# Neighbourhood softmax reworked: the maximum subtraction and the exponential sums move onto the tensor engine, and the projection and score schedule around them is rearranged

A Trainium2 kernel in raw Bass, reviewed for correctness before it was run.

## The reference

~~~python
import numpy as np
import jax
import jax.numpy as jnp
def _softmax(x, axis=-1):
    return jax.nn.softmax(x, axis=axis)
def _gelu(x):
    return jax.nn.gelu(x, approximate=True)
def _silu(x):
    return jax.nn.silu(x)
def _sigmoid(x):
    return jax.nn.sigmoid(x)
def _layernorm(x, axis=-1, eps=1e-05):
    m = jnp.mean(x, axis=axis, keepdims=True)
    v = jnp.var(x, axis=axis, keepdims=True)
    return (x - m) / jnp.sqrt(v + eps)
def _scatter_add(tgt, idx, src, axis=0):
    return tgt.at[idx].add(src)
def _segment_sum(src, seg, n):
    return jax.ops.segment_sum(src, seg, n)
kernel_name = 'mk_conv_preact_d2_conv_nchw512_r4_0ec2b3'
def setup_inputs(seed: int=0):
    np.random.seed(seed)
    _w = jnp.asarray
    def _rec_inputs():
        import jax
        import jax.numpy as jnp
        _gk = jax.random.key(seed)
        x = -0.0003929 + 0.9999 * jax.random.normal(jax.random.fold_in(_gk, 1), (8, 128, 16, 16), jnp.float32)
        return x
    x = _rec_inputs()
    def _L0_conv_setup():
        import jax, jax.numpy as jnp
        import numpy as np
        KERNEL = 3
        DILATIONS = (1, 2, 4, 8)
        NUM_HEADS = 8
        def _unfold3x3(x, dil):
            B, d, H, W = x.shape
            p = dil * (KERNEL - 1) // 2
            xp = jnp.pad(x, ((0, 0), (0, 0), (p, p), (p, p)))
            patches = [xp[:, :, i * dil:i * dil + H, j * dil:j * dil + W] for i in range(KERNEL) for j in range(KERNEL)]
            return jnp.stack(patches, axis=2)
        def _dilate_attention(q, k, v, dil, heads):
            B, d, H, W = q.shape
            hd = d // heads
            scale = hd ** (-0.5)
            N = H * W
            kk = KERNEL * KERNEL
            qh = q.reshape(B, heads, hd, N)
            kp = _unfold3x3(k, dil).reshape(B, heads, hd, kk, N)
            vp = _unfold3x3(v, dil).reshape(B, heads, hd, kk, N)
            attn = jnp.einsum('bhdn,bhdkn->bhnk', qh, kp) * scale
            attn = jax.nn.softmax(attn, axis=-1)
            out = jnp.einsum('bhnk,bhdkn->bnhd', attn, vp)
            return out.reshape(B, H, W, d)
        key = jax.random.key(seed)
        k1, k2, k3 = jax.random.split(key, 3)
        dim = 128
        B, H, W = (8, 16, 16)
        x = jax.random.normal(k1, (B, dim, H, W), dtype=jnp.float32)
        w_qkv = jax.random.normal(k2, (3 * dim, dim), dtype=jnp.float32) * dim ** (-0.5)
        w_gate = jax.random.normal(k3, (len(DILATIONS), dim), dtype=jnp.float32) * dim ** (-0.5)
        b_gate = jnp.zeros((len(DILATIONS),), dtype=jnp.float32)
        return {'x': x, 'w_qkv': w_qkv, 'w_gate': w_gate, 'b_gate': b_gate}
    _L0_conv_all = _L0_conv_setup()
    _L0_conv_in = {k: v for k, v in _L0_conv_all.items() if k in ('w_qkv', 'w_gate', 'b_gate')}
    del _L0_conv_all
    def _L1_conv_setup():
        import jax, jax.numpy as jnp
        import numpy as np
        INC = 128
        OUC = 128
        DIM_1H = 32
        NUM_HS = INC // DIM_1H
        key = jax.random.key(seed)
        k1, k2, k3, k4, k5 = jax.random.split(key, 5)
        embedx = jax.random.normal(k1, (16, INC, 16, 16), dtype=jnp.float32)
        W_qkv = jax.random.normal(k2, (OUC, INC), dtype=jnp.float32) * INC ** (-0.5)
        b_qkv = jax.random.normal(k3, (OUC,), dtype=jnp.float32) * 0.02
        W_proj = jax.random.normal(k4, (OUC, INC), dtype=jnp.float32) * INC ** (-0.5)
        b_proj = jax.random.normal(k5, (OUC,), dtype=jnp.float32) * 0.02
        return {'embedx': embedx, 'W_qkv': W_qkv, 'b_qkv': b_qkv, 'W_proj': W_proj, 'b_proj': b_proj}
    _L1_conv_all = _L1_conv_setup()
    _L1_conv_in = {k: v for k, v in _L1_conv_all.items() if k in ('W_qkv', 'b_qkv', 'W_proj', 'b_proj')}
    del _L1_conv_all
    return {'x': x, 'L0_conv_w_qkv': _L0_conv_in['w_qkv'], 'L0_conv_w_gate': _L0_conv_in['w_gate'], 'L0_conv_b_gate': _L0_conv_in['b_gate'], 'L1_conv_W_qkv': _L1_conv_in['W_qkv'], 'L1_conv_b_qkv': _L1_conv_in['b_qkv'], 'L1_conv_W_proj': _L1_conv_in['W_proj'], 'L1_conv_b_proj': _L1_conv_in['b_proj']}
def reference(x, L0_conv_w_qkv, L0_conv_w_gate, L0_conv_b_gate, L1_conv_W_qkv, L1_conv_b_qkv, L1_conv_W_proj, L1_conv_b_proj):
    import jax
    import jax.numpy as jnp
    def _L0_conv_ref(x, w_qkv, w_gate, b_gate):
        import jax, jax.numpy as jnp
        import numpy as np
        KERNEL = 3
        DILATIONS = (1, 2, 4, 8)
        NUM_HEADS = 8
        def _unfold3x3(x, dil):
            B, d, H, W = x.shape
            p = dil * (KERNEL - 1) // 2
            xp = jnp.pad(x, ((0, 0), (0, 0), (p, p), (p, p)))
            patches = [xp[:, :, i * dil:i * dil + H, j * dil:j * dil + W] for i in range(KERNEL) for j in range(KERNEL)]
            return jnp.stack(patches, axis=2)
        def _dilate_attention(q, k, v, dil, heads):
            B, d, H, W = q.shape
            hd = d // heads
            scale = hd ** (-0.5)
            N = H * W
            kk = KERNEL * KERNEL
            qh = q.reshape(B, heads, hd, N)
            kp = _unfold3x3(k, dil).reshape(B, heads, hd, kk, N)
            vp = _unfold3x3(v, dil).reshape(B, heads, hd, kk, N)
            attn = jnp.einsum('bhdn,bhdkn->bhnk', qh, kp) * scale
            attn = jax.nn.softmax(attn, axis=-1)
            out = jnp.einsum('bhnk,bhdkn->bnhd', attn, vp)
            return out.reshape(B, H, W, d)
        B, C, H, W = x.shape
        nd = len(DILATIONS)
        bd = C // nd
        hpb = NUM_HEADS // nd
        qkv = jnp.einsum('bchw,oc->bohw', x, w_qkv)
        qkv = qkv.reshape(B, 3, nd, bd, H, W)
        outs = []
        for i, dil in enumerate(DILATIONS):
            q, k, v = (qkv[:, 0, i], qkv[:, 1, i], qkv[:, 2, i])
            o = _dilate_attention(q, k, v, dil, hpb)
            outs.append(jnp.transpose(o, (0, 3, 1, 2)))
        pooled = x.mean(axis=(2, 3))
        gate = jax.nn.softmax(pooled @ w_gate.T + b_gate, axis=-1)
        out = jnp.concatenate([outs[i] * gate[:, i][:, None, None, None] for i in range(nd)], axis=1)
        return out
    def _L1_conv_ref(embedx, W_qkv, b_qkv, W_proj, b_proj):
        import jax, jax.numpy as jnp
        import numpy as np
        INC = 128
        OUC = 128
        DIM_1H = 32
        NUM_HS = INC // DIM_1H
        b, c, h, w = embedx.shape
        hw = h * w
        p = jnp.einsum('oc,bchw->bohw', W_qkv, embedx) + b_qkv[None, :, None, None]
        ph = p.reshape(b, NUM_HS, DIM_1H, hw)
        q = ph
        k = ph
        v = ph
        scale = hw ** (-0.5)
        att = jnp.einsum('bhdn,bhen->bhde', q, k) * scale
        att = jax.nn.softmax(att, axis=-1)
        out = jnp.einsum('bhde,bhen->bhdn', att, v).reshape(b, c, h, w)
        out = jnp.einsum('oc,bchw->bohw', W_proj, out) + b_proj[None, :, None, None]
        return out
    def _gn(v, G=32, eps=1e-05):
        B_, C_, H_, W_ = v.shape
        g = v.reshape(B_, G, C_ // G, H_, W_)
        m = jnp.mean(g, axis=(2, 3, 4), keepdims=True)
        s = jnp.var(g, axis=(2, 3, 4), keepdims=True)
        return ((g - m) / jnp.sqrt(s + eps)).reshape(v.shape)
    def _ln_c(v, eps=1e-06):
        m = jnp.mean(v, axis=1, keepdims=True)
        s = jnp.var(v, axis=1, keepdims=True)
        return (v - m) / jnp.sqrt(s + eps)
    def _ln_t(v, eps=1e-05):
        m = jnp.mean(v, axis=-1, keepdims=True)
        s = jnp.var(v, axis=-1, keepdims=True)
        return (v - m) / jnp.sqrt(s + eps)
    def _to_tokens(v):
        B_, C_, H_, W_ = v.shape
        return v.reshape(B_, C_, H_ * W_).transpose(0, 2, 1)
    def _from_tokens(t, like):
        B_, C_, H_, W_ = like.shape
        return t.transpose(0, 2, 1).reshape(B_, C_, H_, W_)
    x = x + _L0_conv_ref(_gn(x), L0_conv_w_qkv, L0_conv_w_gate, L0_conv_b_gate)
    x = x + _L1_conv_ref(_gn(x), L1_conv_W_qkv, L1_conv_b_qkv, L1_conv_W_proj, L1_conv_b_proj)
    return x
_drawn_inputs = setup_inputs
def setup_inputs(seed=0):
    import zlib
    import numpy as np
    out = dict(_drawn_inputs(seed))
    spreads = {'L0_conv_b_gate': (0.0, 0.543)}
    factors = {'L0_conv_w_gate': 8.0, 'L1_conv_b_qkv': 4.119, 'L1_conv_b_proj': 3.984}
    for name, (base, spread) in spreads.items():
        noise = np.random.default_rng([zlib.crc32(name.encode()), seed]).standard_normal(out[name].shape)
        drawn = base * np.exp(spread * noise) if base else spread * noise
        out[name] = jnp.asarray(drawn.astype(out[name].dtype))
    for name, factor in factors.items():
        out[name] = (out[name] * factor).astype(out[name].dtype)
    return out
~~~

## The kernel before

This version passed the check below.

Parts that the change does not touch are left out, as marked.

~~~python
from contextlib import ExitStack
import concourse.bass as bass
from concourse import mybir
P = 128
B, H, W = 8, 16, 16
N = H * W
DIL = (1, 2, 4, 8)
ND = len(DIL)
CD = P // ND
HEADS = 2
HD = CD // HEADS
KK = 9
PHASES = 2
SLOTS = B // PHASES
QP = N // 4
QR = H // 4
GC = 4
H1 = 4
HD1 = P // H1
PAD = [d if d < 4 else 0 for d in DIL]
ROWS = [H + 2 * p for p in PAD]
EPS = 1e-5
SCALE0 = float(HD) ** -0.5
SCALE1 = float(N) ** -0.5
CENTRE_FIRST = (1, 0, 2)
GB = 2
GROUPS = B // GB
NORM_ON_ACT = (4, 6, 1, 3, 5, 7)
NORM_ON_DVE = (2, 3)
POOL_SUMS = (ND, 2)
RSQRT_AFTER = ((1, 0, 4), (1, 1, 0))
F32 = mybir.dt.float32
ALU = mybir.AluOpType
ACT = mybir.ActivationFunctionType
AX = mybir.AxisListType
W_QKV, W_GATE, W_1T, W_PT, W_B1, W_BP, W_BG, W_END = 0, 384, 388, 516, 644, 645, 646, 650
C_ID, C_GRP, C_RED, C_BLK, C_DIL, C_END = 0, 128, 256, 384, 512, 516
def columns(d, ci):
    co = (ci - 1) * d
    return max(0, -co), min(W, W - co), co
def pieces(s):
    d = DIL[s]
    if PAD[s]:
        return [(3, 0, 1, 0, 0, 0, d, H)]
    return [(1, 1, 0, 0, 0, 0, 0, H), (2, 0, 2, d, -d, 0, d, H - d)]
def row_offsets(s, j):
    if PAD[s]:
        return 0, 3
    return (0 if QR * j >= DIL[s] else 1), (3 if QR * j + DIL[s] < H else 2)
def additions(s):
    pairs = [(3 * ci + 1, 3 * ci + ri) for ci, ri in ((1, 0), (0, 0), (1, 2), (0, 2), (2, 0))]
    pairs += [(4, 1), (7, 8), (4, 7)]
    after = [None, None, 0, 1, None, 3, 4, 6]
    return [(t, a, f) for (t, a), f in zip(pairs, after)]
ADDS = len(additions(0))
ADD_NEEDS = (1, 2, 2, 2, 3, 3, 3, 3)
def valid_rows(s, ri):
# ... lines 58 to 60 left out
    return max(0, -ro), min(H, H - ro)
def view(t, offset, dims, p0=0, parts=P):
    step = t[:].ap[0][0]
    return bass.AP(t, p0 * step + offset, [[step, parts]] + [list(x) for x in dims if x[1] > 1])
def build(nc, x, wpack, consts, selc, out):
    with ExitStack() as ctx:
        def sb(name, shape, dtype=F32):
            return ctx.enter_context(nc.sbuf_tensor(name, shape, dtype))
        def sem(name):
            return ctx.enter_context(nc.semaphore(name))
        xt = sb("xt", [P, B, N])
        xn = sb("xn", [P, B, N])
        wp = sb("wp", [P, W_END])
        cs = sb("cs", [P, C_END])
        sel = sb("sel", [P, 2, ND, P])
        q = sb("q", [P, ND, PHASES, N])
        k = [sb(f"k{s}", [P, PHASES, ROWS[s], W]) for s in range(ND)]
        v = [sb(f"v{s}", [P, PHASES, ROWS[s], W]) for s in range(ND)]
        qk = [sb(f"qk{s}", [P, KK, N]) for s in range(ND)]
        pv = [sb(f"pv{s}", [P, KK, N]) for s in range(ND)]
        acc = sb("acc", [P, PHASES, ND, N])
        shifted = sb("shifted", [P, KK, QP])
        expd = sb("expd", [P, KK, QP])
        prob = sb("prob", [P, PHASES, KK, QP])
        smax = sb("smax", [P, QP])
        ssum = sb("ssum", [P, QP])
        srec = sb("srec", [P, QP])
        sums = sb("sums", [P, B, 2])
        sums1 = sb("sums1", [P, B, 2])
        gst = sb("gst", [P, B, 2])
        gsq = sb("gsq", [P, B])
        gvar = sb("gvar", [P, B])
        mhalf = sb("mhalf", [P, B])
        rstd = sb("rstd", [P, B])
        nbias = sb("nbias", [P, B])
        warm = sb("warm", [P, 1])
        pooled = sb("pooled", [P, B])
        pexp = sb("pexp", [P, PHASES, P])
# ... lines 99 to 122 left out
        ps = ctx.enter_context(nc.psum_tensor("ps", [P, 8, 512], F32))
        SC = (4, 6)
        ST = 7
        PROJ_BANKS = (0, 1, 2, 3, 6)
        IDLE_BANK = 5
        BANK = (4, 6, 0, 2)
        Q_IN_PSUM = [(0, s, PHASES - 1) for s in range(2, ND)]
# ... lines 130 to 147 left out
        xn_ready = sem("xn_ready")
        xn_act_ready = sem("xn_act_ready")
        pexp_ready = sem("pexp_ready")
        glog_ready = sem("glog_ready")
        gate_ready = sem("gate_ready")
        gshift_ready = sem("gshift_ready")
        gexp_ready = sem("gexp_ready")
        proj_ready = sem("proj_ready")
        proj_copied = sem("proj_copied")
        q_ready = sem("q_ready")
        qk_ready = sem("qk_ready")
        scores_ready = sem("scores_ready")
        shift_ready = sem("shift_ready")
        exp_ready = sem("exp_ready")
        prob_ready = sem("prob_ready")
        spread_ready = sem("spread_ready")
        pv_ready = sem("pv_ready")
        added = sem("added")
        dve_added = sem("dve_added")
        restored = sem("restored")
        xn1_act_ready = sem("xn1_act_ready")
        xn1_ready = sem("xn1_ready")
        pT_ready = sem("pT_ready")
        pT_copied = sem("pT_copied")
        att_ready = sem("att_ready")
        ashift_ready = sem("ashift_ready")
        aexp_ready = sem("aexp_ready")
# ... lines 175 to 192 left out
        def of_phase(ph):
            return slice(ph, B, PHASES)
        def operands(ph, s, n, target, slot):
            ci, ri = divmod(slot, 3)
            c0, c1, _ = columns(DIL[s], ci)
# ... lines 198 to 221 left out
        def _(pool):
# ... lines 223 to 225 left out
            for s in range(ND):
                if PAD[s]:
                    for t in (k[s], v[s]):
                        for r in (0, PAD[s] + H):
                            last = nc.gpsimd.memset(t[:, :, r:r + PAD[s], :], 0.0)
            last.then_inc(halo_zeroed, 1)
            pool_done = [0]
            def link(ins):
                pool_done[0] += 1
                ins.then_inc(pool_settled, 1)
# ... lines 236 to 260 left out
            for ph in range(PHASES):
                for s in range(POOL_SUMS[ph]):
                    for n, (target, slot, after) in enumerate(additions(s)):
# ... lines 264 to 268 left out
                        o, a, b = operands(ph, s, n, target, slot)
                        nc.gpsimd.tensor_tensor(o, a, b, ALU.add).then_inc(added, 1)
                        if (ph, s, n) in RSQRT_AFTER:
                            g = RSQRT_AFTER.index((ph, s, n))
# ... lines 273 to 277 left out
        def _(act):
            act.dma_start(cs[:, C_GRP:C_GRP + P], consts[:, C_GRP:C_GRP + P]).then_inc(grp_loaded, 16)
            act.wait_ge(cells_set, 1)
            nc.scalar.activation(warm[:], mhalf[:, 0:1], ACT.Exp)
# ... lines 282 to 287 left out
            def load_consts():
                act.dma_start(cs[:, C_ID:C_ID + P], consts[:, C_ID:C_ID + P]).then_inc(c_loaded, 16)
                act.dma_start(cs[:, C_RED:C_END], consts[:, C_RED:C_END]).then_inc(c_loaded, 16)
            def first_norm(b):
                act.wait_ge(nbias_ready, b % PHASES + 1)
                nc.scalar.activation(xn[:, b, :], xt[:, b, :], ACT.Identity, bias=nbias[:, b:b + 1],
                                     scale=rstd[:, b:b + 1]).then_inc(xn_act_ready, 1)
            def copy_tile(n):
                kind, s, ph = tiles[n]
                if n == 0:
                    act.wait_ge(halo_zeroed, 1)
                act.wait_ge(proj_ready, n + 1)
                src = ps[:, PROJ_BANKS[n % len(PROJ_BANKS)], 0:N]
                if kind == 0:
                    nc.scalar.copy(q[:, s, ph, :], src).then_inc(proj_copied, 1)
                else:
                    dst = (k, v)[kind - 1][s][:, ph, PAD[s]:PAD[s] + H, :]
                    nc.scalar.copy(dst, src.rearrange("p (r c) -> p r c", c=W)).then_inc(proj_copied, 1)
            def gate_exp():
                act.wait_ge(gshift_ready, 1)
                nc.scalar.activation(gex[:], gsh[:], ACT.Exp).then_inc(gexp_ready, 1)
            def softmax_exp(ph):
                act.wait_ge(shift_ready, ph + 1)
                if ph:
                    act.wait_ge(prob_ready, ph)
                nc.scalar.activation(expd[:], shifted[:], ACT.Exp, scale=SCALE0).then_inc(exp_ready, 1)
            def squares(g):
                for i in range(GB):
                    b = batch(g, i)
                    act.wait_ge(sum_ready, B + GB * g + i + 1)
                    nc.scalar.activation(pT[:, g, 2 * i:2 * i + 2, :].rearrange("p t n -> p (t n)"), x1[:, b, :],
                                         ACT.Square, accum_out=sums1[:, b, 1:2]).then_inc(square_ready, 1)
            def norm(g, i):
                act.wait_ge(nbias_ready, PHASES + g + 1)
                b = batch(g, i)
                nc.scalar.activation(xn1[:, g, i, :], x1[:, b, :], ACT.Identity, bias=nbias[:, b:b + 1],
                                     scale=rstd[:, b:b + 1]).then_inc(xn1_act_ready, 1)
            def copy_projection(g, i):
                act.wait_ge(p1_ready, GB * g + i + 1)
                nc.scalar.activation(p1[:, g, i, :], ps[:, BANK[g] + i, 0:N], ACT.Identity,
                                     bias=wp[:, W_B1:W_B1 + 1]).then_inc(p1_copied, 1)
            def copy_pT(g, i):
                act.wait_ge(pT_ready, GB * g + i + 1)
                nc.scalar.copy(pT[:, g, 2 * i:2 * i + 2, :].rearrange("p a n -> p (a n)"),
                               ps[:, BANK[g] + i, 0:N]).then_inc(pT_copied, 1)
            def attention_exp(g):
                act.wait_ge(ashift_ready, g + 1)
                nc.scalar.activation(aex[:, g], ash[:, g], ACT.Exp, scale=SCALE1).then_inc(aexp_ready, 1)
            def copy_fused(g, i):
                act.wait_ge(mT_ready, GB * g + i + 1)
                nc.scalar.copy(mT[:, g, i, :], ps[:, BANK[g] + i, 0:P]).then_inc(mT_copied, 1)
            for n in range(8):
                square_sum(n)
# ... lines 341 to 343 left out
                copy_tile(n)
            first_norm(1)
            first_norm(3)
            copy_tile(4)
            load_consts()
            copy_tile(5)
            copy_tile(6)
            first_norm(5)
            first_norm(7)
            for n in range(7, 11):
                copy_tile(n)
            gate_exp()
            for n in range(11, 18):
                copy_tile(n)
            softmax_exp(0)
            for n in range(18, len(tiles)):
                copy_tile(n)
            softmax_exp(1)
            squares(0)
            squares(1)
            for i in range(2):
                norm(0, i)
            for i in range(2):
                norm(1, i)
            for i in range(2):
                copy_projection(0, i)
            copy_projection(1, 0)
            for i in range(2):
# ... lines 372 to 398 left out
        def _(dve):
            settled = [0]
            def link(ins):
                settled[0] += 1
                ins.then_inc(dve_settled, 1)
                dve.wait_ge(dve_settled, settled[0])
            link(nc.vector.memset(signs[:, 0:1], -1.0))
            link(nc.vector.memset(signs[:, 1:2], 1.0))
# ... lines 407 to 409 left out
            def norm_variance(n, bs, bank):
                dve.wait_ge(gstats_ready, n + 1)
                count = len(range(B)[bs])
                link(nc.vector.tensor_tensor(gst[:, bs, :], ps[:, bank, 0:2 * count].rearrange("p (b t) -> p b t", t=2),
                                             view(signs, 0, [[0, count], [1, 2]]), ALU.mult))
                link(nc.vector.tensor_tensor(gsq[:, bs], gst[:, bs, 0], gst[:, bs, 0], ALU.mult))
                nc.vector.scalar_tensor_tensor(out=gvar[:, bs], in0=gst[:, bs, 1], scalar=EPS, in1=gsq[:, bs],
                                               op0=ALU.add, op1=ALU.subtract).then_inc(var_ready, 1)
            def norm_bias(n, bs):
                dve.wait_ge(rstd_ready, n + 1)
                nc.vector.tensor_tensor(nbias[:, bs], gst[:, bs, 0], rstd[:, bs], ALU.mult).then_inc(nbias_ready, 1)
            def first_variance(ph):
                norm_variance(ph, of_phase(ph), ST)
# ... lines 423 to 428 left out
            def channel_sum(n):
                ph, j = divmod(n, SLOTS)
                b = PHASES * j + ph
                dve.wait_ge(x_loaded[n // 2], 16)
                nc.vector.tensor_reduce(sums[:, b, 0:1], xt[:, b, :], AX.X, ALU.add).then_inc(sum_ready, 1)
            def first_norm(b):
                dve.wait_ge(nbias_ready, b % PHASES + 1)
                nc.vector.tensor_scalar(xn[:, b, :], xt[:, b, :], rstd[:, b:b + 1], nbias[:, b:b + 1],
                                        ALU.mult, ALU.add).then_inc(xn_ready, 1)
            def gate_shift():
                dve.wait_ge(glog_ready, 1)
                link(nc.vector.tensor_tensor(glog[:], ps[:, ST, 32:32 + PHASES * ND].rearrange("p (h s) -> p h s", s=ND),
                                             view(wp, W_BG, [[0, PHASES], [1, ND]]), ALU.add))
                link(nc.vector.tensor_reduce(gmax[:], glog[:], AX.X, ALU.max))
                nc.vector.tensor_tensor(gsh[:], glog[:], view(gmax, 0, [[1, PHASES], [0, ND]]),
                                        ALU.subtract).then_inc(gshift_ready, 1)
            def multiply_qk(ph, s, ci):
                if ci == 0:
                    dve.wait_ge(proj_copied, tiles.index((1, s, ph)) + 1)
                if ph and ci == 0:
                    dve.wait_ge(scores_ready, s + 1)
                in_psum = (0, s, ph) in Q_IN_PSUM
                if in_psum and ci == 0:
                    dve.wait_ge(q_ready, len(Q_IN_PSUM))
                c0, c1, co = columns(DIL[s], ci)
                for n, ri, dri, r0, dr, a0, da, rows in pieces(s):
                    o = view(qk[s], (3 * ci + ri) * N + r0 * W + c0, [[dri * N + dr * W, n], [W, rows], [1, c1 - c0]])
                    a = view(ps if in_psum else q, (q_columns(s) if in_psum else (s * PHASES + ph) * N) + r0 * W + c0,
                             [[dr * W, n], [W, rows], [1, c1 - c0]])
                    b = view(k[s], (ph * ROWS[s] + a0) * W + c0 + co, [[da * W, n], [W, rows], [1, c1 - c0]])
                    last = nc.vector.tensor_tensor(o, a, b, ALU.mult)
                if ci == 2:
                    last.then_inc(qk_ready, 1)
            def softmax_shift(ph):
                dve.wait_ge(scores_ready, ND * (ph + 1))
                link(nc.vector.tensor_reduce(smax[:], view(ps, 512 * SC[ph], [[1, QP], [256, 3], [QP, 3]]), AX.XY, ALU.max))
                if ph:
                    dve.wait_ge(exp_ready, ph)
                nc.vector.tensor_tensor(shifted[:].rearrange("p (c r) n -> p c r n", r=3),
                                        view(ps, 512 * SC[ph], [[256, 3], [QP, 3], [1, QP]]),
                                        view(smax, 0, [[0, 3], [0, 3], [1, QP]]), ALU.subtract).then_inc(shift_ready, 1)
            def softmax_divide(ph):
                dve.wait_ge(exp_ready, ph + 1)
                link(nc.vector.tensor_reduce(ssum[:], view(expd, 0, [[1, QP], [QP, KK]]), AX.X, ALU.add))
                link(nc.vector.reciprocal(srec[:], ssum[:]))
                dve.wait_ge(gate_ready, 1)
                nc.vector.scalar_tensor_tensor(out=prob[:, ph, :, :], in0=expd[:], scalar=gate[:, ph:ph + 1],
                                               in1=view(srec, 0, [[0, KK], [1, QP]]), op0=ALU.mult, op1=ALU.mult
                                               ).then_inc(prob_ready, 1)
            def multiply_pv(ph, s, chunk):
                ci = CENTRE_FIRST[chunk]
                c = 12 * ph + 3 * s + chunk
                if chunk == 0:
                    dve.wait_ge(proj_copied, tiles.index((2, s, ph)) + 1)
                dve.wait_ge(spread_ready, c + 1)
                if ph and chunk == 0:
                    dve.wait_ge(added, ADDS * (s + 1))
                c0, c1, co = columns(DIL[s], ci)
                nc_ = c1 - c0
                for n, ri, dri, r0, dr, a0, da, rows in pieces(s):
                    o = view(pv[s], (3 * ci + ri) * N + r0 * W + c0, [[dri * N + dr * W, n], [W, rows], [1, nc_]])
                    if ci == 1 and n == 1:
                        o = view(acc, (ph * ND + s) * N, [[W, rows], [1, nc_]])
                    a = view(ps, 1024 * (c % 2) + 64 * r0 + W * ri + c0, [[W * dri + 64 * dr, n], [64, rows], [1, nc_]])
                    b = view(v[s], (ph * ROWS[s] + a0) * W + c0 + co, [[da * W, n], [W, rows], [1, nc_]])
                    last = nc.vector.tensor_tensor(o, a, b, ALU.mult)
                last.then_inc(pv_ready, 1)
            def add_neighbours(ph, s):
                done = ADDS * (s - POOL_SUMS[ph])
                for n, (target, slot, after) in enumerate(additions(s)):
                    if n == 0 or ADD_NEEDS[n] > ADD_NEEDS[n - 1]:
                        dve.wait_ge(pv_ready, 12 * ph + 3 * s + ADD_NEEDS[n])
                    if after is not None:
                        dve.wait_ge(dve_added, done + after + 1)
                    o, a, b = operands(ph, s, n, target, slot)
                    nc.vector.tensor_tensor(o, a, b, ALU.add).then_inc(dve_added, 1)
            def first_residual(g):
                for i in range(GB):
                    dve.wait_ge(restored, GB * g + i + 1)
                    b = batch(g, i)
                    nc.vector.scalar_tensor_tensor(out=x1[:, b, :], in0=ps[:, BANK[g] + i, 0:N], scalar=1.0,
                                                   in1=xt[:, b, :], op0=ALU.mult, op1=ALU.add,
                                                   accum_out=sums1[:, b, 0:1]).then_inc(sum_ready, 1)
            def attention_shift(g):
                dve.wait_ge(att_ready, g + 1)
                att = ps[:, BANK[g]:BANK[g] + GB, 0:HD1]
                link(nc.vector.tensor_reduce(amax[:, g], att, AX.X, ALU.max))
                nc.vector.tensor_tensor(ash[:, g], att, view(amax, GB * g, [[1, GB], [0, HD1]]),
                                        ALU.subtract).then_inc(ashift_ready, 1)
            def attention_divide(g):
                dve.wait_ge(aexp_ready, g + 1)
                link(nc.vector.tensor_reduce(asum[:, g], aex[:, g], AX.X, ALU.add))
                link(nc.vector.reciprocal(arec[:, g], asum[:, g]))
# ... lines 522 to 526 left out
            def second_residual(g, i):
                dve.wait_ge(fin_ready, GB * g + i + 1)
                b = batch(g, i)
                nc.vector.scalar_tensor_tensor(out=x1[:, b, :], in0=ps[:, BANK[g] + i, 0:N],
                                               scalar=wp[:, W_BP:W_BP + 1], in1=x1[:, b, :], op0=ALU.add,
                                               op1=ALU.add).then_inc(out_ready, 1)
            def norm(g, i):
                b = batch(g, i)
                dve.wait_ge(nbias_ready, PHASES + g + 1)
                nc.vector.tensor_scalar(xn1[:, g, i, :], x1[:, b, :], rstd[:, b:b + 1], nbias[:, b:b + 1],
                                        ALU.mult, ALU.add).then_inc(xn1_ready, 1)
            for n in range(5):
                channel_sum(n)
# ... lines 540 to 547 left out
            for i in range(3):
                multiply_qk(0, 0, i)
            for i in range(3):
                multiply_qk(0, 1, i)
            for i in range(2):
                multiply_qk(0, 2, i)
            gate_shift()
            multiply_qk(0, 2, 2)
            for i in range(3):
                multiply_qk(0, 3, i)
            for i in range(2):
                multiply_qk(1, 0, i)
            softmax_shift(0)
            multiply_qk(1, 0, 2)
            multiply_qk(1, 1, 0)
            softmax_divide(0)
            for i in range(1, 3):
                multiply_qk(1, 1, i)
            multiply_qk(1, 2, 0)
            for i in range(3):
                multiply_pv(0, 0, i)
            for i in range(1, 3):
                multiply_qk(1, 2, i)
            for i in range(2):
                multiply_pv(0, 1, i)
            for i in range(3):
                multiply_qk(1, 3, i)
            multiply_pv(0, 1, 2)
            for i in range(3):
                multiply_pv(0, 2, i)
            softmax_shift(1)
            for i in range(2):
                multiply_pv(0, 3, i)
            softmax_divide(1)
            multiply_pv(0, 3, 2)
            for i in range(3):
                multiply_pv(1, 0, i)
            multiply_pv(1, 1, 0)
            first_residual(0)
            multiply_pv(1, 1, 1)
            second_variance(0)
            first_residual(1)
            multiply_pv(1, 1, 2)
            second_variance(1)
            for i in range(2):
                multiply_pv(1, 2, i)
            second_norm_bias(0)
            second_norm_bias(1)
            multiply_pv(1, 2, 2)
            multiply_pv(1, 3, 0)
            add_neighbours(1, 2)
# ... lines 599 to 628 left out
        def _(pe):
            def mm(o, w, m, start=True, stop=True):
                return nc.tensor.matmul(o, w, m, start=start, stop=stop)
            def keep_clock(n, bank=IDLE_BANK):
                for _ in range(n):
                    mm(ps[:, bank, 0:P], xt[:, 0, 0:P], xt[:, 0, 0:P])
            def first_stats(ph):
# ... lines 636 to 641 left out
                mm(ps[:, ST, 0:2 * SLOTS].rearrange("p (j t) -> p j t", t=2), cs[:, C_GRP:C_GRP + P],
                   sums[:, of_phase(ph), :]).then_inc(gstats_ready, 1)
            def project(n):
                kind, s, ph = tiles[n]
                if n == 0:
                    pe.wait_ge(w_loaded, 16)
                bank = PROJ_BANKS[n % len(PROJ_BANKS)]
                if n >= len(PROJ_BANKS):
                    pe.wait_ge(proj_copied, n - len(PROJ_BANKS) + 1)
                w0 = W_QKV + P * kind + CD * s
                for j in range(SLOTS):
                    b = PHASES * j + ph
                    if n % (3 * ND) == 0:
                        every = [PHASES * i + h for h in range(PHASES) for i in range(SLOTS)]
                        same = [x for x in every if (x in NORM_ON_ACT) == (b in NORM_ON_ACT)]
                        pe.wait_ge(xn_act_ready if b in NORM_ON_ACT else xn_ready, same.index(b) + 1)
                    last = mm(ps[32 * j:32 * j + 32, bank, 0:N], wp[:, w0:w0 + CD], xn[:, b, :])
                last.then_inc(proj_ready, 1)
            def project_query(s):
                pe.wait_ge(shift_ready, 1)
                for j in range(SLOTS):
                    last = mm(view(ps, q_columns(s), [[1, N]], 32 * j, 32), wp[:, W_QKV + CD * s:W_QKV + CD * s + CD],
                              xn[:, PHASES * j + PHASES - 1, :])
                last.then_inc(q_ready, 1)
            def gate_logits():
                pe.wait_ge(pexp_ready, PHASES)
                pe.wait_ge(var_ready, PHASES)
                for ph in range(PHASES):
                    last = mm(ps[:, ST, 32 + ND * ph:32 + ND * ph + ND], pexp[:, ph, :], wp[:, W_GATE:W_GATE + ND])
                last.then_inc(glog_ready, 1)
            def sum_scores(ph, s):
                if s == 0 and ph:
                    pe.wait_ge(proj_copied, len(tiles))
                    pe.wait_ge(gshift_ready, 1)
                if s == 0 and ph == 0:
                    pe.wait_ge(c_loaded, 32)
                pe.wait_ge(qk_ready, ND * ph + s + 1)
                w = cs[:, C_RED + 32 * s:C_RED + 32 * s + 32]
                for ci, n in ((0, 2), (2, 1)) if s == 0 else ((0, 1), (1, 1), (2, 1)):
                    c0, c1, _ = columns(DIL[s], ci) if s else (0, W, 0)
                    for j in range(4):
                        i0, i1 = row_offsets(s, j)
                        def dims(offset, slot):
                            if s == 0:
                                return [[offset, n], [slot, 3], [1, QP]]
                            return [[slot, i1 - i0], [W, QR], [1, c1 - c0]]
                        o = view(ps, 512 * SC[ph] + 256 * ci + QP * i0 + c0, dims(256, QP), 32 * j, 32)
                        m = view(qk[s], (3 * ci + i0) * N + QP * j + c0, dims(3 * N, N))
                        last = mm(o, w, m, start=(s == 0), stop=(s == ND - 1 and ci > 0))
                last.then_inc(scores_ready, 1)
            def spread(ph, s, chunk):
                ci = CENTRE_FIRST[chunk]
                c = 12 * ph + 3 * s + chunk
                if c % 12 == 0:
                    pe.wait_ge(prob_ready, ph + 1)
                if c == 0:
                    pe.wait_ge(sel_loaded, 64)
                    pe.wait_ge(proj_copied, len(tiles))
                if c >= 2:
                    pe.wait_ge(pv_ready, c - 1)
                c0, c1, _ = columns(DIL[s], ci)
                for j in (0, 2, 1, 3):
                    i0, i1 = row_offsets(s, j)
                    dims = lambda slot, row: [[slot, i1 - i0], [row, QR], [1, c1 - c0]]
                    o = view(ps, 1024 * (c % 2) + 64 * QR * j + W * i0 + c0, dims(W, 64))
                    half = 64 * (j // 2)
                    m = view(prob, (ph * KK + 3 * ci + i0) * QP + c0, dims(QP, W), half, 64)
                    last = mm(o, sel[half:half + 64, j % 2, s, :], m)
                last.then_inc(spread_ready, 1)
            def restore(g):
                ph, first = g // 2, GB * (g % 2)
                if g % 2 == 0:
                    pe.wait_ge(added, ADDS * sum(POOL_SUMS[:ph + 1]))
                    if POOL_SUMS[ph] < ND:
                        pe.wait_ge(dve_added, ADDS * (ND - POOL_SUMS[ph]))
                if ph == 0:
                    pe.wait_ge(shift_ready, g + 1)
                    pe.wait_ge(qk_ready, ND * PHASES)
                if g == 2:
                    pe.wait_ge(pv_ready, 12 * PHASES)
                for i in range(GB):
                    for s in range(ND):
                        last = mm(ps[32 * s:32 * s + 32, BANK[g] + i, 0:N],
                                  ident[:, 32 * (first + i):32 * (first + i) + 32], acc[:, ph, s, :])
                    last.then_inc(restored, 1)
            def group_stats(g):
                pe.wait_ge(sum_ready, B + GB * (g + 1))
                pe.wait_ge(square_ready, B + GB * (g + 1))
                mm(ps[:, BANK[g], 0:2 * GB].rearrange("p (i t) -> p i t", t=2), cs[:, C_GRP:C_GRP + P],
                   sums1[:, group(g), :]).then_inc(gstats_ready, 1)
            def project_second(g, i):
                if g in NORM_ON_DVE:
                    pe.wait_ge(xn1_ready, GB * (g - NORM_ON_DVE[0]) + i + 1)
                else:
                    pe.wait_ge(xn1_act_ready, GB * g + i + 1)
                mm(ps[:, BANK[g] + i, 0:N], wp[:, W_1T:W_1T + P], xn1[:, g, i, :]).then_inc(p1_ready, 1)
            def transpose(g, i):
                pe.wait_ge(p1_copied, GB * g + i + 1)
                for t in range(2):
                    last = nc.tensor.transpose(ps[:, BANK[g] + i, P * t:P * t + P],
                                               p1[:, g, i, P * t:P * t + P], ident)
                last.then_inc(pT_ready, 1)
            def attention(g):
                for i in range(GB):
                    pe.wait_ge(pT_copied, GB * g + i + 1)
                    for t in range(2):
                        for h in range(H1):
                            w = pT[:, g, 2 * i + t, HD1 * h:HD1 * h + HD1]
                            last = mm(ps[32 * h:32 * h + 32, BANK[g] + i, 0:HD1], w, w,
                                      start=(t == 0), stop=(t == 1))
                last.then_inc(att_ready, 1)
            def fuse(g, i):
                pe.wait_ge(ablk_ready, GB * g + i + 1)
                mm(ps[:, BANK[g] + i, 0:P], ablk[:, g, i, :], wp[:, W_PT:W_PT + P]).then_inc(mT_ready, 1)
            def finish(g, i):
                pe.wait_ge(mT_copied, GB * g + i + 1)
                mm(ps[:, BANK[g] + i, 0:N], mT[:, g, i, :], p1[:, g, i, :]).then_inc(fin_ready, 1)
            pe.wait_ge(x_loaded[0], 16)
            keep_clock(4)
            first_stats(0)
            keep_clock(5)
            first_stats(1)
            for n in range(11):
                project(n)
            gate_logits()
            sum_scores(0, 0)
            project(11)
            project(12)
            sum_scores(0, 1)
            project(13)
            project(14)
            for i in range(2, 4):
                sum_scores(0, i)
            for n in range(15, 18):
                project(n)
            for i in range(2, ND):
                project_query(i)
            for n in range(18, len(tiles)):
                project(n)
            sum_scores(1, 0)
            for i in range(2):
                spread(0, 0, i)
            keep_clock(3)
            spread(0, 0, 2)
            for i in range(2):
                spread(0, 1, i)
            sum_scores(1, 1)
            keep_clock(1)
            spread(0, 1, 2)
            spread(0, 2, 0)
            sum_scores(1, 2)
            keep_clock(1)
            for i in range(1, 3):
                spread(0, 2, i)
            sum_scores(1, 3)
            for i in range(2):
                spread(0, 3, i)
            keep_clock(2)
            spread(0, 3, 2)
            keep_clock(6)
            for i in range(3):
                spread(1, 0, i)
            spread(1, 1, 0)
            restore(0)
            spread(1, 1, 1)
            group_stats(0)
            restore(1)
            spread(1, 1, 2)
            group_stats(1)
            for i in range(2):
                spread(1, 2, i)
            keep_clock(2, BANK[1] + 1)
            spread(1, 2, 2)
            keep_clock(1, BANK[1] + 1)
            spread(1, 3, 0)
            for i in range(2):
                project_second(0, i)
# ... lines 819 to 860 left out
def kernel(**inputs):
    import numpy as np
    import concourse.bacc as bacc
    from concourse.bass_utils import run_bass_kernel_spmd
    def get(name):
        return np.asarray(inputs[name])
    wpack = np.concatenate([
        get("L0_conv_w_qkv").T, get("L0_conv_w_gate").T, get("L1_conv_W_qkv").T, get("L1_conv_W_proj").T,
        get("L1_conv_b_qkv")[:, None], get("L1_conv_b_proj")[:, None],
        np.broadcast_to(get("L0_conv_b_gate"), (P, ND))], axis=1)
    p = np.arange(P)
    score = np.arange(32)
    head_of = 2 * (p // CD) + p % CD // HD
    reduce_ = np.zeros((P, ND, 32), np.float32)
    for s in range(ND):
        reduce_[p, s, 8 * s + head_of] = 1
    consts = np.concatenate([
        np.eye(P, dtype=np.float32), (p[:, None] // GC == p // GC).astype(np.float32) / (GC * N), reduce_.reshape(P, -1),
        (p[:, None] // HD1 == p // HD1).astype(np.float32),
        (p[:, None] % 32 // 8 == np.arange(ND)).astype(np.float32)], axis=1)
    selc = np.zeros((32, ND, P), np.float32)
    for s in range(ND):
        selc[:, s, :] = score[:, None] == 8 * s + head_of
    arrays = {"x_dram": np.ascontiguousarray(get("x").reshape(B, P, N)),
              "wpack_dram": np.ascontiguousarray(wpack), "consts_dram": np.ascontiguousarray(consts),
              "selc_dram": selc}
    nc = bacc.Bacc("TRN2", target_bir_lowering=False, num_devices=1)
    args = [nc.dram_tensor(n, a.shape, mybir.dt.from_np(a.dtype), kind="ExternalInput").ap() for n, a in arrays.items()]
    out = nc.dram_tensor("out_dram", (B, P, N), F32, kind="ExternalOutput").ap()
    build(nc, *args, out)
    r = run_bass_kernel_spmd(nc, [arrays], core_ids=[0])
    return r.results[0]["out_dram"].reshape(B, P, H, W)
~~~

## The change

The first layer's softmax is taken largely off the vector engine. The vector engine still computes the per-pixel maximum. The tensor engine subtracts it by accumulating a negative identity times `smax` onto the scores in PSUM, the scalar engine takes the exponential straight from PSUM, and nine identity matmuls sum the exponentials. `shifted` and `ssum` disappear from SBUF, and the projections, score sums, spreads and clock-keeping matmuls are reordered to cover the new cross-engine steps.

~~~diff
--- before.py
+++ after.py
@@ -33,9 +33,9 @@
 ALU = mybir.AluOpType
 ACT = mybir.ActivationFunctionType
 AX = mybir.AxisListType
 W_QKV, W_GATE, W_1T, W_PT, W_B1, W_BP, W_BG, W_END = 0, 384, 388, 516, 644, 645, 646, 650
-C_ID, C_GRP, C_RED, C_BLK, C_DIL, C_END = 0, 128, 256, 384, 512, 516
+C_ID, C_GRP, C_RED, C_BLK, C_DIL, C_NEG, C_END = 0, 128, 256, 384, 512, 516, 644
 def columns(d, ci):
     co = (ci - 1) * d
     return max(0, -co), min(W, W - co), co
 def pieces(s):
@@ -78,13 +78,11 @@
         v = [sb(f"v{s}", [P, PHASES, ROWS[s], W]) for s in range(ND)]
         qk = [sb(f"qk{s}", [P, KK, N]) for s in range(ND)]
         pv = [sb(f"pv{s}", [P, KK, N]) for s in range(ND)]
         acc = sb("acc", [P, PHASES, ND, N])
-        shifted = sb("shifted", [P, KK, QP])
         expd = sb("expd", [P, KK, QP])
         prob = sb("prob", [P, PHASES, KK, QP])
         smax = sb("smax", [P, QP])
-        ssum = sb("ssum", [P, QP])
         srec = sb("srec", [P, QP])
         sums = sb("sums", [P, B, 2])
         sums1 = sb("sums1", [P, B, 2])
         gst = sb("gst", [P, B, 2])
@@ -156,10 +154,12 @@
         proj_copied = sem("proj_copied")
         q_ready = sem("q_ready")
         qk_ready = sem("qk_ready")
         scores_ready = sem("scores_ready")
+        max_ready = sem("max_ready")
         shift_ready = sem("shift_ready")
         exp_ready = sem("exp_ready")
+        ssum_ready = sem("ssum_ready")
         prob_ready = sem("prob_ready")
         spread_ready = sem("spread_ready")
         pv_ready = sem("pv_ready")
         added = sem("added")
@@ -309,9 +309,10 @@
             def softmax_exp(ph):
                 act.wait_ge(shift_ready, ph + 1)
                 if ph:
                     act.wait_ge(prob_ready, ph)
-                nc.scalar.activation(expd[:], shifted[:], ACT.Exp, scale=SCALE0).then_inc(exp_ready, 1)
+                nc.scalar.activation(expd[:].rearrange("p (c r) n -> p c (r n)", r=3),
+                                     view(ps, 512 * SC[ph], [[256, 3], [1, 3 * QP]]), ACT.Exp, scale=SCALE0).then_inc(exp_ready, 1)
             def squares(g):
                 for i in range(GB):
                     b = batch(g, i)
                     act.wait_ge(sum_ready, B + GB * g + i + 1)
@@ -352,12 +353,12 @@
             first_norm(7)
             for n in range(7, 11):
                 copy_tile(n)
             gate_exp()
-            for n in range(11, 18):
+            for n in range(11, 17):
                 copy_tile(n)
             softmax_exp(0)
-            for n in range(18, len(tiles)):
+            for n in range(17, len(tiles)):
                 copy_tile(n)
             softmax_exp(1)
             squares(0)
             squares(1)
@@ -458,20 +459,17 @@
                     b = view(k[s], (ph * ROWS[s] + a0) * W + c0 + co, [[da * W, n], [W, rows], [1, c1 - c0]])
                     last = nc.vector.tensor_tensor(o, a, b, ALU.mult)
                 if ci == 2:
                     last.then_inc(qk_ready, 1)
-            def softmax_shift(ph):
+            def softmax_max(ph):
                 dve.wait_ge(scores_ready, ND * (ph + 1))
-                link(nc.vector.tensor_reduce(smax[:], view(ps, 512 * SC[ph], [[1, QP], [256, 3], [QP, 3]]), AX.XY, ALU.max))
                 if ph:
-                    dve.wait_ge(exp_ready, ph)
-                nc.vector.tensor_tensor(shifted[:].rearrange("p (c r) n -> p c r n", r=3),
-                                        view(ps, 512 * SC[ph], [[256, 3], [QP, 3], [1, QP]]),
-                                        view(smax, 0, [[0, 3], [0, 3], [1, QP]]), ALU.subtract).then_inc(shift_ready, 1)
+                    dve.wait_ge(shift_ready, ph)
+                nc.vector.tensor_reduce(smax[:], view(ps, 512 * SC[ph], [[1, QP], [256, 3], [QP, 3]]), AX.XY,
+                                        ALU.max).then_inc(max_ready, 1)
             def softmax_divide(ph):
-                dve.wait_ge(exp_ready, ph + 1)
-                link(nc.vector.tensor_reduce(ssum[:], view(expd, 0, [[1, QP], [QP, KK]]), AX.X, ALU.add))
-                link(nc.vector.reciprocal(srec[:], ssum[:]))
+                dve.wait_ge(ssum_ready, ph + 1)
+                link(nc.vector.reciprocal(srec[:], ps[:, SC[ph] + 1, 0:QP]))
                 dve.wait_ge(gate_ready, 1)
                 nc.vector.scalar_tensor_tensor(out=prob[:, ph, :, :], in0=expd[:], scalar=gate[:, ph:ph + 1],
                                                in1=view(srec, 0, [[0, KK], [1, QP]]), op0=ALU.mult, op1=ALU.mult
                                                ).then_inc(prob_ready, 1)
@@ -556,27 +554,26 @@
             for i in range(3):
                 multiply_qk(0, 3, i)
             for i in range(2):
                 multiply_qk(1, 0, i)
-            softmax_shift(0)
+            softmax_max(0)
             multiply_qk(1, 0, 2)
-            multiply_qk(1, 1, 0)
+            for i in range(3):
+                multiply_qk(1, 1, i)
             softmax_divide(0)
-            for i in range(1, 3):
-                multiply_qk(1, 1, i)
-            multiply_qk(1, 2, 0)
+            for i in range(3):
+                multiply_qk(1, 2, i)
             for i in range(3):
                 multiply_pv(0, 0, i)
-            for i in range(1, 3):
-                multiply_qk(1, 2, i)
             for i in range(2):
                 multiply_pv(0, 1, i)
             for i in range(3):
                 multiply_qk(1, 3, i)
             multiply_pv(0, 1, 2)
-            for i in range(3):
+            multiply_pv(0, 2, 0)
+            softmax_max(1)
+            for i in range(1, 3):
                 multiply_pv(0, 2, i)
-            softmax_shift(1)
             for i in range(2):
                 multiply_pv(0, 3, i)
             softmax_divide(1)
             multiply_pv(0, 3, 2)
@@ -657,9 +654,9 @@
                         pe.wait_ge(xn_act_ready if b in NORM_ON_ACT else xn_ready, same.index(b) + 1)
                     last = mm(ps[32 * j:32 * j + 32, bank, 0:N], wp[:, w0:w0 + CD], xn[:, b, :])
                 last.then_inc(proj_ready, 1)
             def project_query(s):
-                pe.wait_ge(shift_ready, 1)
+                pe.wait_ge(exp_ready, 1)
                 for j in range(SLOTS):
                     last = mm(view(ps, q_columns(s), [[1, N]], 32 * j, 32), wp[:, W_QKV + CD * s:W_QKV + CD * s + CD],
                               xn[:, PHASES * j + PHASES - 1, :])
                 last.then_inc(q_ready, 1)
@@ -688,8 +685,19 @@
                         o = view(ps, 512 * SC[ph] + 256 * ci + QP * i0 + c0, dims(256, QP), 32 * j, 32)
                         m = view(qk[s], (3 * ci + i0) * N + QP * j + c0, dims(3 * N, N))
                         last = mm(o, w, m, start=(s == 0), stop=(s == ND - 1 and ci > 0))
                 last.then_inc(scores_ready, 1)
+            def shift_scores(ph):
+                pe.wait_ge(max_ready, ph + 1)
+                for first, n in ((0, 2), (2, 1)):
+                    last = nc.tensor.matmul(view(ps, 512 * SC[ph] + 256 * first, [[256, n], [1, 3 * QP]]), cs[:, C_NEG:C_NEG + P],
+                              view(smax, 0, [[0, n], [0, 3], [1, QP]]), start=False, stop=True, skip_group_check=True)
+                last.then_inc(shift_ready, 1)
+            def sum_exponentials(ph):
+                pe.wait_ge(exp_ready, ph + 1)
+                for slot in range(KK):
+                    last = mm(ps[:, SC[ph] + 1, 0:QP], ident, expd[:, slot, :], start=(slot == 0), stop=(slot == KK - 1))
+                last.then_inc(ssum_ready, 1)
             def spread(ph, s, chunk):
                 ci = CENTRE_FIRST[chunk]
                 c = 12 * ph + 3 * s + chunk
                 if c % 12 == 0:
@@ -714,9 +722,9 @@
                     pe.wait_ge(added, ADDS * sum(POOL_SUMS[:ph + 1]))
                     if POOL_SUMS[ph] < ND:
                         pe.wait_ge(dve_added, ADDS * (ND - POOL_SUMS[ph]))
                 if ph == 0:
-                    pe.wait_ge(shift_ready, g + 1)
+                    pe.wait_ge(prob_ready, g + 1)
                     pe.wait_ge(qk_ready, ND * PHASES)
                 if g == 2:
                     pe.wait_ge(pv_ready, 12 * PHASES)
                 for i in range(GB):
@@ -771,14 +779,17 @@
             project(13)
             project(14)
             for i in range(2, 4):
                 sum_scores(0, i)
-            for n in range(15, 18):
+            for n in range(15, 17):
                 project(n)
+            shift_scores(0)
+            for n in range(17, 20):
+                project(n)
+            sum_exponentials(0)
             for i in range(2, ND):
                 project_query(i)
-            for n in range(18, len(tiles)):
-                project(n)
+            project(20)
             sum_scores(1, 0)
             for i in range(2):
                 spread(0, 0, i)
             keep_clock(3)
@@ -789,17 +800,17 @@
             keep_clock(1)
             spread(0, 1, 2)
             spread(0, 2, 0)
             sum_scores(1, 2)
-            keep_clock(1)
+            sum_scores(1, 3)
+            spread(0, 2, 1)
+            shift_scores(1)
+            spread(0, 2, 2)
+            spread(0, 3, 0)
+            sum_exponentials(1)
             for i in range(1, 3):
-                spread(0, 2, i)
-            sum_scores(1, 3)
-            for i in range(2):
                 spread(0, 3, i)
-            keep_clock(2)
-            spread(0, 3, 2)
-            keep_clock(6)
+            keep_clock(5)
             for i in range(3):
                 spread(1, 0, i)
             spread(1, 1, 0)
             restore(0)
@@ -876,9 +887,9 @@
         reduce_[p, s, 8 * s + head_of] = 1
     consts = np.concatenate([
         np.eye(P, dtype=np.float32), (p[:, None] // GC == p // GC).astype(np.float32) / (GC * N), reduce_.reshape(P, -1),
         (p[:, None] // HD1 == p // HD1).astype(np.float32),
-        (p[:, None] % 32 // 8 == np.arange(ND)).astype(np.float32)], axis=1)
+        (p[:, None] % 32 // 8 == np.arange(ND)).astype(np.float32), -np.eye(P, dtype=np.float32)], axis=1)
     selc = np.zeros((32, ND, P), np.float32)
     for s in range(ND):
         selc[:, s, :] = score[:, None] == 8 * s + head_of
     arrays = {"x_dram": np.ascontiguousarray(get("x").reshape(B, P, N)),
~~~

## The check

The check is the build for the chip, then a run in the instruction-level simulator with its race detector on. The run must end, and the outputs must be finite and agree with the reference within bounds. The ways it can end:

A. it passes
B. a data race: two accesses to the same memory (SBUF, PSUM or DRAM) that nothing orders, a PSUM bank conflict among them
C. a semaphore race: a wait that different increments can meet, or an increment or clear that is not ordered with a wait and can change what the wait sees
D. deadlock or hang: instructions wait on each other for ever, whether the build finds the cycle, the simulator stops, or the run times out
E. NaN or inf turns up in an output or on the way
F. wrong values: finite, but they differ from the reference by more than the check allows
G. a read of memory that was never written or still holds another tile's data, or an access out of bounds
H. the build refuses the kernel: no space, an operand or instruction that the hardware rules do not allow, or a check of the builder such as low-precision accumulation
I. the chip stops the program with an error

## The review, before the run

**Projection tile count (least trusted).** The definition of `tiles` is not shown, but its length follows from its users.
- `tiles.index((1, s, ph))` and `tiles.index((2, s, ph))` are evaluated for every `s` and `ph`, so 8 k tiles and 8 v tiles are present.
- `multiply_qk` reads SBUF `q` for every pair outside `Q_IN_PSUM`, which holds two entries, (0,2,1) and (0,3,1). Only `copy_tile` writes `q`, so 6 q tiles are present.
- The total is 22, indices 0 to 21. The test `n % (3 * ND) == 0` agrees: 12 tiles in phase 0, then 10 in phase 1.

The old tensor program issued 0–10, 11, 12, 13, 14, 15–17 and `range(18, len(tiles))`, which is all 22. The new one issues 0–10, 11–14, `range(15, 17)`, `range(17, 20)` and `project(20)`. That is 21 calls, and nothing issues `project(21)`.

`proj_ready` therefore stops at 21. The scalar engine still runs `for n in range(17, len(tiles))`. At `copy_tile(21)` it executes `act.wait_ge(proj_ready, n + 1)`, which asks for 22, so `proj_copied` also stops at 21. The tensor engine goes from `project(20)` into `sum_scores(1, 0)`, where `pe.wait_ge(proj_copied, len(tiles))` asks for 22. Each engine waits on the other. The vector engine then stalls for `spread_ready` at `multiply_pv(0, 0, 0)`. The only escape is a list of 21 tiles, which the visible readers exclude.

**Scores in PSUM.** Phase 0 uses bank 4 columns 0–191 and 256–447, and bank 5 columns 0–191. `shift_scores` covers exactly those, one bank per matmul. `sum_scores` with `s == 0` starts the group on all four quadrants and sets the written bits of those columns. By the Trainium skill's PSUM page, a matmul without the start flag then adds, so `start=False` gives score minus maximum.

**Order around the softmax.** Maximum, subtraction, exponential, sum and reciprocal are chained by `max_ready`, `shift_ready`, `exp_ready` and `ssum_ready`, each incremented once per phase.
- `smax` is rewritten only after `dve.wait_ge(shift_ready, ph)`.
- `expd` is rewritten only after `prob_ready`, which follows the sum matmuls through `ssum_ready`.

**Banks used again.**
- `sum_exponentials` overwrites bank 5 or 7 after `exp_ready`.
- `project_query` now waits for `exp_ready`. Its columns must lie in bank 4, because the old program already ran `keep_clock` on bank 5 while those queries were live.
- The next `keep_clock` on bank 5 follows `spread(0, 0, 0)`, which waits for `prob_ready`, so the reciprocal has finished reading.
- `restore` waits for `prob_ready` at `g + 1`, which covers banks 4–5 and then 6–7.
- Projections 17–19 use banks 2, 3 and 6, away from the exponential's reads of banks 4 and 5.

**Rest of the new schedule.**
- `shift_scores(0)` needs `softmax_max(0)`, which needs the first phase-1 keys; tiles up to 16 are issued and copied before it.
- `sum_scores(1, 3)` needs `qk_ready` at 8, which the vector engine reaches after `multiply_pv(0, 1, 1)`; the spreads for that come earlier.
- `spread(0, 3, 0)` needs `pv_ready` at 8, supplied after `softmax_max(1)`.
- `softmax_divide(1)` follows `multiply_pv(0, 3, 1)`, whose spread follows `sum_exponentials(1)`, which waits only on the scalar engine.

No other cycle appears.

**Constants.** `C_NEG` is 516 and `C_END` is 644. The host appends 128 columns of negative identity. The `C_RED:C_END` load covers them, and `c_loaded` at 32 precedes their use.

**Shapes and numerics.** The exponential's input and output are both 3 by 192. In `shift_scores` the output is 2 by 192 while the moving operand is 2 by 3 by 64; the element counts agree but the ranks differ, a small risk if the builder compares shapes. Reading several PSUM banks in one scalar instruction is allowed. The arithmetic is the same fp32 softmax.

A 4%, B 2%, C 1%, D 85%, E 1%, F 2%, G 1%, H 4%, I 0%.

Forecast: D

## The result

The version deadlocked.

~~~text
DeadlockException: Deadlock detected!
simulate(): machine quiescent with 21 timeline(s) still parked — deadlock:
  core 0 I-122: parked on SemWait { wait: SyncWait { sync_type: semaphore, id: 137, ant_name: Some("pv_ready"), wait_mode: sem_ge_imm, wait_value: Some(1), wait_reg: None }, receive_overhead_ns: 35 }
  core 0 I-124: parked on DeviceAcquire { device: Engine { engine: Pool, component: WAIT_STAGE }, role: OTHER, parts: DeviceParts { mask: 65535, mode: 0 } }
  core 0 I-126: parked on DeviceAcquire { device: Engine { engine: Pool, component: WAIT_STAGE }, role: OTHER, parts: DeviceParts { mask: 65535, mode: 0 } }
  core 0 I-128: parked on DeviceAcquire { device: Engine { engine: Pool, component: WAIT_STAGE }, role: OTHER, parts: DeviceParts { mask: 65535, mode: 0 } }
  core 0 I-130: parked on DeviceAcquire { device: Engine { engine: Pool, component: WAIT_STAGE }, role: OTHER, parts: DeviceParts { mask: 65535, mode: 0 } }
  core 0 I-132: parked on DeviceAcquire { device: Engine { engine: Pool, component: WAIT_STAGE }, role: OTHER, parts: DeviceParts { mask: 65535, mode: 0 } }
  core 0 I-134: parked on DeviceAcquire { device: Engine { engine: Pool, component: WAIT_STAGE }, role: OTHER, parts: DeviceParts { mask: 65535, mode: 0 } }
  core 0 I-136: parked on DeviceAcquire { device: Engine { engine: Pool, component: WAIT_STAGE }, role: OTHER, parts: DeviceParts { mask: 65535, mode: 0 } }
  core 0 I-138: parked on DeviceAcquire { device: Engine { engine: Pool, component: WAIT_STAGE }, role: OTHER, parts: DeviceParts { mask: 65535, mode: 0 } }
  core 0 I-146: parked on DeviceAcquire { device: Engine { engine: Pool, component: ISSUE_QUEUE }, role: OTHER, parts: DeviceParts { mask: 65535, mode: 0 } }
  core 0 I-308: parked on SemWait { wait: SyncWait { sync_type: semaphore, id: 126, ant_name: Some("proj_ready"), wait_mode: sem_ge_imm, wait_value: Some(22), wait_reg: None }, receive_overhead_ns: 8 }
  core 0 I-310: parked on DeviceAcquire { device: Engine { engine: Activation, component: WAIT_STAGE }, role: OTHER, parts: DeviceParts { mask: 65535, mode: 0 } }
  core 0 I-493: parked on SemWait { wait: SyncWait { sync_type: semaphore, id: 136, ant_name: Some("spread_ready"), wait_mode: sem_ge_imm, wait_value: Some(1), wait_reg: None }, receive_overhead_ns: 7 }
  core 0 I-495: parked on DeviceAcquire { device: Engine { engine: DVE, component: WAIT_STAGE }, role: OTHER, parts: DeviceParts { mask: 65535, mode: 0 } }
  core 0 I-497: parked on DeviceAcquire { device: Engine { engine: DVE, compon
~~~

## The repair

A later version passed the same check. Against the failing version:

~~~diff
--- before.py
+++ after.py
@@ -782,19 +782,20 @@
                 sum_scores(0, i)
             for n in range(15, 17):
                 project(n)
             shift_scores(0)
             for n in range(17, 20):
                 project(n)
             sum_exponentials(0)
             for i in range(2, ND):
                 project_query(i)
-            project(20)
+            for n in range(20, len(tiles)):
+                project(n)
             sum_scores(1, 0)
             for i in range(2):
                 spread(0, 0, i)
             keep_clock(3)
             spread(0, 0, 2)
             for i in range(2):
                 spread(0, 1, i)
             sum_scores(1, 1)
             keep_clock(1)
~~~

## Why

**The fault.** The change split the projection schedule of the tensor engine into new pieces and dropped one tile. The version before ended with `for n in range(18, len(tiles)):`, which took every remaining tile. The changed program issues these calls:

- `for n in range(11):` gives 11 calls.
- `project(11)` to `project(14)` bring the count to 15.
- `for n in range(15, 17):` brings it to 17.
- `for n in range(17, 20):` brings it to 20.
- `project(20)` brings it to 21.

Each call ends with `last.then_inc(proj_ready, 1)`, so `proj_ready` can reach 21 and no more. The scalar engine's loop was also re-split, but it kept its open end: `for n in range(17, len(tiles)):`. With 22 tiles its last trip is n = 21, and `act.wait_ge(proj_ready, n + 1)` asks for 22. The tool shows exactly that wait: `ant_name: Some("proj_ready")` with `wait_value: Some(22)`.

**How the stall spreads.** In the scalar program, `copy_tile(21)` is the last trip before `softmax_exp(1)`. In the tensor program, `project(20)` comes first and `sum_scores(1, 0)` follows, with no later `project` call in the order printed. The scalar engine therefore waits for an increment that no shown instruction makes.

Having parked there, it has copied tiles 0 to 20, so `proj_copied` stands at 21. `sum_scores(1, 0)` begins with `pe.wait_ge(proj_copied, len(tiles))`, which needs 22, so the tensor engine would stop behind the scalar engine. The first `spread(0, 0, i)` stands after that point in the tensor program.

The vector engine reaches `multiply_pv(0, 0, 0)` and waits at `dve.wait_ge(spread_ready, c + 1)` with c = 0. That matches the parked `spread_ready` wait for 1. The vector engine's product would have raised `pv_ready` to 1, and the GPSIMD engine is parked on that.

**The repair.** It replaces `project(20)` with

`for n in range(20, len(tiles)):`
`project(n)`

This issues tile 21 as well, and `proj_ready` reaches 22. The scalar engine copies the tile, `proj_copied` reaches 22, and `sum_scores(1, 0)` proceeds. The added call brings no new cycle: its own wait is `proj_copied` at 21 − 5 + 1 = 17, and tiles 0 to 16 are copied before `softmax_exp(0)`.

This is a cure, because the missing projection is computed and its increment follows from it. Lowering the scalar engine's wait to 21 would only have removed the stall: `copy_tile(21)` would then copy whatever its PSUM bank held before, and one tile of q, k or v would hold stale data (not run).

**What has nothing to do with it.** The diff against the failing version has this one hunk. `shift_scores`, `sum_exponentials`, `C_NEG`, the new semaphores, the exponential read from PSUM and the vector engine's new order are the same in the version that passed.

**Not settled.** The definition of `tiles` is in lines left out. The wait for 22 shows at least 22 entries, and the readers of the list give 22. The printed message breaks off before any tensor engine entry, so that engine's parking place comes from the code. Which kind, dilation and phase tile 21 holds is not shown.

## On a chip

The fault would hang a chip too: by the code, no instruction ever raises `proj_ready` to 22, so the scalar engine's wait cannot be met and the other engines stop behind it. The Trainium skill's page "Debugging Trainium Hangs" lists an unsatisfiable set of semaphore waits as a cause of kernel hangs, which end as an execution timeout. No run on a chip is shown.

## The review in hindsight

The forecast was right, and so was the cause. The deciding step was to get the length of the hidden list from its users (8 k tiles, 8 v tiles and 6 q tiles) and to set that against the calls: "That is 21 calls, and nothing issues `project(21)`." It then named the wait for 22 on `proj_ready` and the vector engine's stall on `spread_ready` at `multiply_pv(0, 0, 0)`. The tool message shows both.

One sentence is loose: "Each engine waits on the other." The scalar engine's wait does not depend on the tensor engine leaving `sum_scores(1, 0)`, because no `project(21)` stands after that point. Without the `proj_copied` wait the scalar engine would still park for ever (not run). The root is a missing increment, and the tensor engine's wait is one of its consequences.

The doubt about operand ranks in `shift_scores` was given a small chance under H. The repaired version passed the build with that line unchanged, so it was harmless.

## What to carry to other kernels

When a loop over all the items of a list is cut into pieces to interleave other work, count the items in the pieces and compare the total with the list's length on every engine that walks it. A last piece written as a fixed index, beside a partner engine that still runs to `len(...)`, deserves a count first. The total of increments on a semaphore must reach the largest value that any wait asks for. If the list's definition is out of sight, its length can often be worked out from the lookups that must succeed.
